# A change to a kernel

A Trainium2 kernel in raw Bass. Each change is traced through the code before it is run; then its result is given, and at the end why.

## The inputs

From the reference program:

~~~python
kernel_name = 'mk_early_fusion_d1_tok_img768_r4_623f56'
~~~

The reference program's inputs, by name, type and shape:

~~~text
x: float32 [32, 3, 112, 112]
txt: float32 [32, 32, 192]
L0_tok_pl_w: float32 [192, 3, 16, 16]
L0_tok_pl_b: float32 [192]
L0_tok_pl_dw: float32 [192, 1, 3, 3]
L0_tok_pl_pw: float32 [192, 192, 1, 1]
L0_tok_pl_pwb: float32 [192]
L0_tok_pg_w1: float32 [192, 768, 1, 1]
L0_tok_pg_b1: float32 [192]
L0_tok_pg_dw: float32 [192, 1, 3, 3]
L0_tok_pg_pw: float32 [192, 192, 1, 1]
L0_tok_pg_pwb: float32 [192]
L0_tok_pg_w2: float32 [192, 192, 1, 1]
L0_tok_pg_b2: float32 [192]
L0_tok_alpha: float32 [1, 192, 1, 1]
L0_tok_f1_dw: float32 [192, 1, 3, 3]
L0_tok_f1_pw: float32 [192, 192, 1, 1]
L0_tok_f1_pwb: float32 [192]
L0_tok_f2_dw: float32 [192, 1, 3, 3]
L0_tok_f2_pw: float32 [192, 192, 1, 1]
L0_tok_f2_pwb: float32 [192]
L0_tok_f3_dw: float32 [192, 1, 3, 3]
L0_tok_f3_pw: float32 [192, 192, 1, 1]
L0_tok_f3_pwb: float32 [192]
L0_tok_ln_g: float32 [192]
L0_tok_ln_b: float32 [192]
L0_tok_cls: float32 [1, 1, 192]
L0_attn_w_norm1: float32 [192]
L0_attn_W_in: float32 [384, 192]
L0_attn_W_gate: float32 [384, 192]
L0_attn_W_xproj: float32 [128, 384]
L0_attn_W_dt: float32 [384, 96]
L0_attn_b_dt: float32 [384]
L0_attn_A_log: float32 [384, 16]
L0_attn_D_skip: float32 [384]
L0_attn_W_out: float32 [192, 384]
L0_attn_w_ffn_norm: float32 [192]
L0_attn_W_up: float32 [512, 192]
L0_attn_W_gate_ffn: float32 [512, 192]
L0_attn_W_down: float32 [192, 512]
L0_ffn_ln1_g: float32 [192]
L0_ffn_ln1_b: float32 [192]
L0_ffn_in_proj_w: float32 [576, 192]
L0_ffn_in_proj_b: float32 [576]
L0_ffn_out_proj_w: float32 [192, 192]
L0_ffn_out_proj_b: float32 [192]
L0_ffn_ln2_g: float32 [192]
L0_ffn_ln2_b: float32 [192]
L0_ffn_router_w: float32 [8, 192]
L0_ffn_router_b: float32 [8]
L0_ffn_w1: float32 [8, 192, 768]
L0_ffn_b1: float32 [8, 768]
L0_ffn_w2: float32 [8, 768, 192]
L0_ffn_b2: float32 [8, 192]
~~~

## The kernel

This version passes the check below. Parts that the changes do not touch are left out, as marked.

~~~python
import itertools
from contextlib import ExitStack
import numpy as np
import concourse.bass as bass
from concourse import mybir
F32 = mybir.dt.float32
BF16 = mybir.dt.bfloat16
I32 = mybir.dt.int32
ALU = mybir.AluOpType
ACT = mybir.ActivationFunctionType
AX = mybir.AxisListType
B = 32
D = 192
HD = D // 2
# ... lines 15 to 17 left out
S = 1 + PATCHES + TXT
# ... lines 19 to 23 left out
    def __init__(self, eng, sem, base=0):
        self.eng, self.sem, self.base, self.n = eng, sem, base, 0
# ... lines 26 to 33 left out
def stack(base, *tensors):
    at = {}
    for name, size in tensors:
        at[name] = base
        base += -(-size // 32) * 32
    return at, base
# ... lines 40 to 55 left out
V_DSKIP = 111
# ... lines 57 to 61 left out
V_N = 125
CH = 4
# ... lines 64 to 76 left out
def tokenizer(nc, ctx, at, ps, H, vec, ident, eye, xcol, w_pl, w_pg, had, pw_mix, w96, vecs, pwb_row, lng_row, lnb_row, cls_row, txt):
    if True:
        def sb(name, shape, dt=F32):
            return nc.alloc_sbuf_tensor_at(name, shape, dt, offset=at[name])
        sems = []
        def sem(name):
            sems.append(ctx.enter_context(nc.semaphore(name)))
            return sems[-1]
# ... lines 85 to 102 left out
        TWO, PAIRS = ROW * GRID + PATCHES, IM // 2
        T0 = P1[0:TWO].rearrange("p k n -> p (k n)")[:, 0:CH * PAIRS * D].rearrange("p (b c) -> p b c", b=CH * PAIRS)
        rows = sb("rows", [TWO, 3, D])
# ... lines 106 to 296 left out
        def scalar(act, tail):
# ... lines 298 to 310 left out
            for k in range(2):
                own.did(act.activation(gate[:, 4 + k:5 + k], vec[0:HD, V_PG_B2 + k:V_PG_B2 + k + 1], ACT.Copy,
                                       scale=gate[:, k:k + 1]))
                n = own.did(act.activation(gate[:, 6 + k:7 + k], vec[0:HD, V_PL_PWB + k:V_PL_PWB + k + 1], ACT.Copy,
                                           scale=gate[:, 2 + k:3 + k]))
# ... lines 316 to 405 left out
        def vector(v, tail):
# ... lines 407 to 444 left out
            def third_sums(c):
                v.wait_ge(s_lr, c + 1)
# ... lines 447 to 473 left out
        def gpsimd(g, tail):
# ... lines 475 to 496 left out
            for w in range(WAVES):
# ... lines 498 to 512 left out
                if 0 <= w - 2 < CH:
# ... lines 514 to 518 left out
                    i.then_inc(s_lr, 1)
# ... lines 520 to 522 left out
        tok = Stage()
        tok.sync, tok.tensor, tok.scalar, tok.vector, tok.gpsimd, tok.sems = sync, tensor, scalar, vector, gpsimd, sems
        tok.s_out, tok.s_cls, tok.s_t0, tok.s_lr, tok.s_sum, tok.s_tapped, tok.s_dwf, tok.s_t1 = s_out, s_cls, s_t0, s_lr, s_sum, s_tapped, s_dwf, s_t1
        return tok
G = 4
N = G * S
ROUNDS = B // G
INNER = 384
NI = INNER // 128
STATE = 16
FFN = 512
NF = FFN // 128
EXPERTS = 8
TILES = B * S * 2 // 128 + EXPERTS - 1
RW = 208
# ... lines 538 to 542 left out
HEADS = 12
DH = 16
DFF = 768
KF = DFF // 128
U32 = mybir.dt.uint32
GROUPS = ((0, 8), (8, 28), (28, 32))
def attention_front(nc, ctx, at, ps, H, vec, ident, w_qk, w_v, w_ao, w_r, rows_c, cst):
    def sb(name, shape, dt=F32):
        return nc.alloc_sbuf_tensor_at(name, shape, dt, offset=at[name])
    def sem(name):
        return ctx.enter_context(nc.semaphore(name))
# ... lines 554 to 561 left out
    s_w = sem("c_w"); s_cst = sem("c_cst"); s_qb = sem("c_qb"); s_x2 = sem("c_x2s"); s_tr = sem("c_tr"); s_x2T = sem("c_x2T")
# ... lines 563 to 565 left out
    def loads(sp):
        for dst, src in ((wqk, w_qk), (wv, w_v), (wao, w_ao), (wr, w_r), (cs, cst)):
            sp.dma_start(dst[:], src).then_inc(s_w, 16)
        sp.dma_start(bro[:], rows_c.rearrange("(a n) -> a n", a=1).broadcast_to([S, 2 * D + EXPERTS])).then_inc(s_w, 16)
    def fills(g):
        g.memset(nh[:], -0.5).then_inc(s_nh, 1)
        g.memset(V[:], 1.0).then_inc(s_cst, 1)
        g.memset(kB[:], 0.0).then_inc(s_cst, 1)
        g.memset(XS[:], 0.0).then_inc(s_cst, 1)
        g.memset(inc[:], 0.0).then_inc(s_cst, 1)
# ... lines 576 to 611 left out
    def scale_bias(act):
        act.activation(qb[:], vec[:, V_QB:V_QB + 3], ACT.Copy, scale=0.25).then_inc(s_qb, 1)
        act.wait_ge(s_qb, 1)
    def keep_rows(act, j, place):
        for k in range(2):
            act.wait_ge(s_tr, j * 2 + (k + 1))
            act.activation(x2T[:, k, :], ps[0:HD, place(f"RT{k}"), 0:N], ACT.Identity, bias=vec[0:HD, V_LN1_B + k:V_LN1_B + k + 1],
                           scale=vec[0:HD, V_LN1_G + k:V_LN1_G + k + 1]).then_inc(s_x2T, 1)
    def keep_queries(act, j, par, place):
        for m_ in range(3):
            act.wait_ge(s_q, j * 3 + (m_ + 1))
            act.activation(qT[:, par, m_, :], ps[:, place(f"Q{m_}"), 0:N], ACT.Identity, bias=qb[:, m_:m_ + 1],
                           scale=0.25).then_inc(s_qT, 1)
# ... lines 625 to 642 left out
    fr.s_w, fr.s_cst, fr.s_x2, fr.s_tr, fr.s_x2T, fr.s_q, fr.s_k, fr.s_qT, fr.s_kT, fr.s_v, fr.s_V, fr.s_r1 = (
        s_w, s_cst, s_x2, s_tr, s_x2T, s_q, s_k, s_qT, s_kT, s_v, s_V, s_r1)
# ... lines 645 to 648 left out
def mamba(nc, ctx, block, at, ps, tok, fr, H, vec, ident, w_zg, w_x, w_dt, a_log, w_o, w_ug, w_dn, onehot, b_d, xs):
    if True:
        def sb(name, shape, dt=F32):
            return nc.alloc_sbuf_tensor_at(name, shape, dt, offset=at[name])
        def sem(name):
# ... lines 654 to 663 stand in the diff
        RING = 4
# ... lines 665 to 676 stand in the diff
        SIDE, SIDE0, BANK_A, BANK_C, BANK_Y = 2, 6, 0, 2, 4
        HALF = NI * N // 2
# ... lines 679 to 700 stand in the diff
        def bank(name):
            return SIDE0 + PLACE[name] % SIDE
        WIDE = {f"{w_}{m}": BANK_Y + (2 * m + k) % 4 for m in range(FFN // 128) for k, w_ in enumerate("GU")}
        WIDE.update(N0=BANK_Y, N1=BANK_Y + 1)
        def is_last(p):
            return isinstance(p, int) and p == ROUNDS - 1
        def wide(name, p):
            return WIDE[name] if is_last(p) else bank(name)
        def program(engine, scan_first, step, pre, post, ending, side_first=False, done=(), late=lambda: None):
# ... lines 710 to 734 left out
        def _(sp):
# ... lines 736 to 744 left out
            for j in range(ROUNDS):
                par = j % 2
                sp.wait_ge(s_Bs, j + 1)
                if j >= 2:
                    sp.wait_ge(s_bx, (j - 1) * STATE)
                sp.dma_start(b_d[par], Bs[:]).then_inc(s_bd, 16)
                sp.wait_ge(s_bd, 16 * (j + 1))
                for g in range(STATE // GROUP):
                    rows = slice(g * GROUP, (g + 1) * GROUP)
                    sp.dma_start(Bb[:, par, rows, :],
                                 b_d[par, rows, :].rearrange("(a s) n -> a s n", a=1).broadcast_to([128, GROUP, N])).then_inc(s_Bb[g], 16)
                if j == 0:
                    sp.wait_ge(tok.s_out[CH - 1], 32)
# ... lines 758 to 760 left out
                    for s_ in tok.sems:
                        sp.sem_clear(s_)
                part = BUCKET_ROWS // ROUNDS
                sp.dma_start(xs[j * part:(j + 1) * part, :].rearrange("(n p) c -> p n c", p=128),
                             zero[:].rearrange("p (a c) -> p a c", a=1).broadcast_to([128, part // 128, RW])).then_inc(s_zf, 16)
            sp.wait_ge(s_dt, ROUNDS)
            sp.wait_ge(s_P3, ROUNDS)
# ... lines 768 to 772 left out
        def _(pe):
            def free(name, mine, other):
                n = PLACE[name]
                side = SIDE_TILES[n][1]
                for back in range(1, len(SIDE_TILES) // SIDE + 1):
# ... lines 778 to 784 stand in the diff
                    if not isinstance(index, int) or index >= 0:
                        pe.wait_ge(s_free, index * per + at)
                    return
            def turn(src, names, done, mine, other):
                for k in range(2):
                    free(names[k], mine, other)
# ... lines 791 to 800 left out
            def step_size(name, m, j, other):
                free(name, j, other)
                pe.matmul(ps[:, bank(name), 0:N], wdt[:, m * 128:(m + 1) * 128], dtin[:], start=True, stop=True).then_inc(s_dtp, 1)
            def pre(j, par, s, other):
                if s == 2:
                    pe.wait_ge(s_hn, j + 1)
                    turn(hn, ("RT0", "RT1"), s_tr, j, other)
                if s in (3, 4, 5):
                    m = s - 3
                    if m == 0:
                        pe.wait_ge(s_cst, 1)
                        pe.wait_ge(s_hT, j * 2 + 2)
                    free(f"RI{m}", j, other)
# ... lines 814 to 825 stand in the diff
                    step_size("D1", 1, j, other)
                if s == 9:
                    step_size("D2", 2, j, other)
            def post(p, par, s, other):
                if s == 1:
                    pe.wait_ge(s_y, p + 1)
                    for h in range(2):
                        free(f"O{h}", p, other)
                        for q in range(2):
                            c = (2 * h + q) * S
                            for k in range(NI):
                                mm = pe.matmul(ps[0:S, bank(f"O{h}"), q * D:(q + 1) * D], y[:, k * N + c:k * N + c + S], wo[:, k, :],
                                               start=k == 0, stop=k == NI - 1)
# ... lines 839 to 851 stand in the diff
                if s == 14:
                    pe.wait_ge(s_av, p * 4 + 4)
                    for h in range(2):
                        if not is_last(p):
                            free(f"N{h}", p, other)
# ... lines 857 to 862 left out
            def spread_c(i, par, t):
                at_least(pe, s_hc, i * STATE + t - 1)
                if t % STATE == 0:
                    pe.wait_ge(s_P3, i + t // STATE + 1)
                pe.matmul(ps[:, BANK_C + t % 2, 0:N], sel[:, t % STATE, :], P3[:, (par + t // STATE) % 2, :],
                          start=True, stop=True).then_inc(s_pc, 1)
            def first():
                pe.wait_ge(tok.s_t0, CH * IM // 4)
                pe.sem_inc(s_left, 1)
# ... lines 872 to 881 stand in the diff
                mm.then_inc(s_ys, 1)
# ... lines 883 to 889 stand in the diff
            EARLY = (2, 3, 4)
            def tail(point):
                for s in {"first gates": (2, 3), "second gates": (4,)}[point]:
# ... lines 893 to 920 left out
        def _(act):
            def keep_turned(dst, names, v_, done, kept, j):
                high = slice(64, 128)
                act.wait_ge(done, j * 2 + 1)
                act.activation(dst[:, 0, :], ps[:, bank(names[0]), 0:N], ACT.Identity, bias=0.0, scale=vec[:, v_:v_ + 1]).then_inc(kept, 1)
# ... lines 926 to 932 left out
            def softplus_in(j, m):
                if isinstance(j, int) and j == 0 and m == 0:
                    act.wait_ge(s_cst, 2)
# ... lines 936 to 944 stand in the diff
            def pre(j, par, s, other):
                if s == 0:
                    if isinstance(j, int) and j == 0:
                        act.wait_ge(s_r1, 1)
                    for q in range(G):
                        h_, b = rows_of(j, q)
                        a = act.activation(hn[:, q, :], h_, ACT.Identity, bias=nb12[:, b], scale=r12[:, b])
                    a.then_inc(s_hn, 1)
                if s == 2:
                    keep_turned(hT, ("RT0", "RT1"), V_H_NORM, s_tr, s_hT, j)
# ... lines 955 to 972 stand in the diff
                if s == 9:
                    softplus_in(j, 2)
                    act.wait_ge(s_xd, j * 3 + 3)
                    act.activation(f2(u[:]), f2(ax[:]), ACT.Exp, scale=-1.0).then_inc(s_u, 1)
                if s == 11 and other is None:
                    logarithm(j)
                if s == 14:
                    if other is not None:
                        act.wait_ge(s_x1, other * 2 + 2)
                    for q in range(G):
                        h_, b = rows_of(j, q)
                        act.activation(xl[:, par, q, :], h_, ACT.Identity, bias=nb1[:, b], scale=r1[:, b]).then_inc(s_xl, 1)
            def post(p, par, s, other):
                if s in (3, 4):
# ... lines 987 to 990 left out
                    if h == 1:
                        act.wait_ge(s_sq, p * G + G)
                        act.activation(ms[:], ss[:], ACT.Copy, bias=1e-6, scale=1.0 / D).then_inc(s_ms, 1)
                if s == 5:
                    act.wait_ge(s_rr, p + 1)
                    for q in range(G):
# ... lines 997 to 1004 stand in the diff
                    if m == 1 and other is not None:
                        logarithm(other)
                    act.wait_ge(s_g, p * 4 + (m + 1))
                    act.activation(th[:, m % 2, :], ps[:, wide(f"G{m}", p), 0:N], ACT.Tanh, scale=0.5).then_inc(s_th, 1)
            def decays(i, par, t):
                for h, parts in ((0, ((0, 0, G, 0), (1, 0, G // 2, N))), (1, ((1, G // 2, G, 0), (2, 0, G, N // 2)))):
                    at_least(act, s_scan, 2 * (i * STATE + t) + (h - 1))
# ... lines 1012 to 1018 left out
                    a.then_inc(s_ab, 1)
            def first():
                act.sem_inc(s_left, 1)
                act.wait_ge(s_A2, 1)
                act.activation(f2(A[:]), f2(A[:]), ACT.Exp).then_inc(s_A, 1)
                act.wait_ge(s_A, 1)
                act.activation(f2(A[:]), f2(A[:]), ACT.Copy, scale=-1.0).then_inc(s_A, 1)
                act.wait_ge(s_A, 2)
# ... lines 1027 to 1041 stand in the diff
                fr.scale_bias(act)
                fr.keep_rows(act, 0, fr.place)
                post(last, 1, 7, None)
                post(last, 1, 10, None)
                post(last, 1, 11, None)
                act.wait_ge(fr.s_cst, 4)
# ... lines 1048 to 1056 left out
        def _(v):
# ... lines 1058 to 1060 left out
            def chunk_stats(c):
                a = slice(c * IM, (c + 1) * IM)
                v.wait_ge(tok.s_out[c], 32)
# ... lines 1064 to 1072 left out
                own.need(own.n)
                v.sem_inc(s_var, 1)
            def pre(j, par, s, other):
                if s in (3, 4, 5):
# ... lines 1077 to 1088 stand in the diff
                    v.wait_ge(s_w1, 1)
                    v.tensor_tensor(f2(ax[:]), f2(u[:]), f2(ax[:]), ALU.subtract).then_inc(s_sp, 1)
                    v.wait_ge(s_sp, 1)
                    v.tensor_tensor(f2(ax[:]), f2(ax[:]), f2(rl[:]), ALU.add).then_inc(s_sp, 1)
                    v.wait_ge(s_sp, 2)
                    v.wait_ge(s_c1, 1)
                    v.wait_ge(tok.s_sum, 8 * 2 * CH)
# ... lines 1096 to 1107 stand in the diff
                    for h in range(2):
                        v.wait_ge(s_o, p * 2 + (h + 1))
                        v.tensor_tensor(x1[:, 2 * h:2 * h + 2, :], xl[:, par, 2 * h:2 * h + 2, :],
                                        ps[0:S, bank(f"O{h}"), 0:2 * D].rearrange("p (j c) -> p j c", j=2), ALU.add).then_inc(s_x1, 1)
                if s in (10, 11, 12, 13):
# ... lines 1113 to 1117 left out
                    v.scalar_tensor_tensor(av[:, m, :], th[:, m % 2, :], 0.5, ps[:, wide(f"U{m}", p), 0:N], ALU.mult, ALU.mult).then_inc(s_av, 1)
# ... lines 1119 to 1125 left out
            def scan(i, t):
                for h in range(2):
                    v.wait_ge(s_ab, 2 * (i * STATE + t) + (h + 1))
                    if h == 0:
                        v.wait_ge(s_bx, i * STATE + (t + 1))
                        at_least(v, s_ys, i * STATE + (t - LONG + 1))
                    c = slice(h * HALF, (h + 1) * HALF)
                    v.tensor_tensor_scan(f2(hs[:, t % LONG])[:, c], ps[:, BANK_A + h, 0:HALF], f2(Bx[:, t % RING])[:, c],
                                         0.0, ALU.mult, ALU.add).then_inc(s_scan, 1)
            def first():
                v.sem_inc(s_left, 1)
                scan(0, 0)
            def step(i, par, s, last):
                v.wait_ge(s_scan, 2 * (i * STATE + s) + 2)
                v.wait_ge(s_pc, i * STATE + (s + 1))
# ... lines 1141 to 1148 stand in the diff
                if point == "last but one taps":
                    v.wait_ge(tok.s_cls, 32)
                    chunk_stats(0)
# ... lines 1152 to 1158 stand in the diff
                if point == "last taps":
# ... lines 1160 to 1165 stand in the diff
            v.sem_inc(s_H, 2)
            pre(0, 0, 6, None)
            v.wait_ge(s_wA, 16)
            v.tensor_scalar(f2(A[:]), f2(A[:]), 80.0, None, ALU.min).then_inc(s_A2, 1)
# ... lines 1170 to 1176 stand in the diff
                post(last, 1, 1, None)
                v.wait_ge(fr.s_r1, 1)
                fr.rows_in(v, 0)
                v.wait_ge(s_H, 2 * ROUNDS)
# ... lines 1181 to 1192 left out
                v.wait_ge(fr.s_cst, 4)
# ... lines 1194 to 1196 left out
        def _(g):
            def chunk_roots(c):
                a = slice(c * IM, (c + 1) * IM)
                g.wait_ge(s_var, c + 1)
                g.tensor_tensor(root[:, :, a], root[:, :, a], nh[:], ALU.pow).then_inc(s_root, 1)
                g.wait_ge(s_root, c + 1)
                g.tensor_tensor(nb[:, :, a], root[:, :, a], negm[:, a].rearrange("p (a b) -> p a b", a=1).broadcast_to([S, 2, IM]),
                                ALU.mult).then_inc(s_r1, 1)
# ... lines 1205 to 1211 stand in the diff
                    g.tensor_scalar(f2(ax[:]), f2(u[:]), 1.0, -1.0, ALU.add, ALU.add).then_inc(s_w1, 1)
                    g.wait_ge(s_w1, j + 1)
                    g.tensor_tensor(f2(ax[:]), f2(u[:]), f2(ax[:]), ALU.subtract).then_inc(s_sp, 1)
                    g.wait_ge(s_sp, j * 2 + 1)
                    g.tensor_tensor(f2(ax[:]), f2(ax[:]), f2(rl[:]), ALU.add).then_inc(s_sp, 1)
                if s == 11:
                    g.wait_ge(s_c1, j + 1)
                    g.wait_ge(s_sp, j * 2 + 2)
                    g.tensor_tensor(f2(dt[:, par]), f2(ax[:]), f2(lnw[:]), ALU.add).then_inc(s_dt, 1)
# ... lines 1221 to 1232 left out
            def inputs(i, par, t):
# ... lines 1234 to 1239 left out
                g.tensor_tensor(Bx[:, t % RING], dtz[:, p],
                                Bb[:, p, t % STATE, :].rearrange("p (a n) -> p a n", a=1).broadcast_to([128, NI, N]),
                                ALU.mult).then_inc(s_bx, 1)
            def first():
                g.wait_ge(tok.s_tapped, CH)
                g.wait_ge(tok.s_dwf[2], CH)
# ... lines 1246 to 1261 left out
            def ending(last):
                g.wait_ge(s_bx, ROUNDS * STATE)
# ... lines 1264 to 1274 left out
FIRST = 12
FULL_ROUNDS = 4
assert (FULL_ROUNDS * G * S * 2 - EXPERTS * 127) // 128 >= FIRST
def attention(nc, ctx, block, at, ps, fr, left, H, out, xs, W1, W2, te, to, ident, vec, w1d, w2d, b2d):
    if True:
        def sb(name, shape, dt=F32):
            return nc.alloc_sbuf_tensor_at(name, shape, dt, offset=at[name])
        def sem(name):
            return ctx.enter_context(nc.semaphore(name))
        mv, r1, r12, nh, wqk, wv, wao, wr, bro, cs = fr.mv, fr.r1, fr.r12, fr.nh, fr.wqk, fr.wv, fr.wao, fr.wr, fr.bro, fr.cs
        kB, V, XS, inc, turned, x2, x2T, qT = fr.kB, fr.V, fr.XS, fr.inc, fr.turned, fr.x2, fr.x2T, fr.qT
        s_w, s_cst, s_x2, s_tr, s_x2T, s_q, s_k, s_qT, s_kT, s_v, s_V, s_r1 = (
# ... lines 1287 to 1305 left out
        s_PTv = sem("c_PTv"); s_av = sem("c_av"); s_rc = sem("c_rc"); s_ao = sem("c_ao"); s_at = sem("c_at"); s_aoT = sem("c_aoT"); s_op = sem("c_op")
# ... lines 1307 to 1322 left out
        def bank(name):
            return SIDE0 + PLACE[name] % 2
# ... lines 1325 to 1335 left out
        def program(engine, step, front, norm=lambda p, par, q: None, route=lambda i, par, q: None):
# ... lines 1337 to 1346 left out
        def _(sp):
# ... lines 1348 to 1358 left out
            sp.dma_start(ex.b2[:], b2d.rearrange("(a e) d -> a e d", a=1).broadcast_to([128, EXPERTS, D])).then_inc(s_b2, 16)
# ... lines 1360 to 1377 left out
        def _(pe):
            pe.wait_ge(s_cst, 4)
# ... lines 1380 to 1382 left out
            def free(name, i):
                n = PLACE[name]
                for k in range(n - 2, n - 2 - len(SIDE_TILES), -2):
                    _, off, s_free, per, at = SIDE_TILES[k]
                    r = i + off if k >= 0 else i - 1 + off
                    if is_round(r):
                        pe.wait_ge(s_free, r * per + at)
                        return
# ... lines 1391 to 1526 left out
        def _(act):
# ... lines 1528 to 1535 left out
            def route(i, par, q):
                if q == 0 and is_round(i - 2):
                    for k in range(2):
                        act.wait_ge(s_nt, (i - 2) * 2 + (k + 1))
                        act.activation(xnT[:, k, :], ps[0:HD, bank(f"NT{k}"), 0:N], ACT.Identity,
                                       bias=vec[0:HD, V_LN2_B + k:V_LN2_B + k + 1],
                                       scale=vec[0:HD, V_LN2_G + k:V_LN2_G + k + 1]).then_inc(s_xnT, 1)
# ... lines 1543 to 1870 left out
def experts(nc, ctx, at, ps, out, W1, W2, te, to, ident, vec, xs, s_s, s_tab, s_b2):
    if True:
        def sb(name, shape, dt=F32):
            return nc.alloc_sbuf_tensor_at(name, shape, dt, offset=at[name])
        def sem(name):
            return ctx.enter_context(nc.semaphore(name))
        xg = sb("xg", [128, 2, RW]); xT = sb("xT", [HD + 1, 2, 2, 128]); hb = sb("hb", [128, 2, DFF])
        hT = sb("hT_", [128, 2, KF, 128]); yb = sb("yb", [128, 2, D]); yt = sb("yt", [128, 4, D]); b2 = sb("b2", [128, EXPERTS, D])
# ... lines 1879 to 1881 left out
        s_cst = sem("e_cst"); s_tx = sem("e_tx"); s_xT = sem("e_xT"); s_h = sem("e_h"); s_ge = sem("e_ge"); s_cp = sem("e_cp")
# ... lines 1883 to 1917 left out
        def tensor(pe):
# ... lines 1919 to 1929 left out
            def up(j, p, e):
                pe.wait_ge(s_xT, j + 1)
                if isinstance(j, int) and j == 0:
                    pe.wait_ge(s_cst, 1)
# ... lines 1934 to 1947 left out
            def down(j, p, e, between):
# ... lines 1949 to 1955 left out
                mm.then_inc(s_y, 1)
# ... lines 1957 to 1994 left out
        def vector(v):
            t = Stage()
            def ones():
                v.memset(xT[HD:HD + 1], 1.0).then_inc(s_cst, 1)
# ... lines 1999 to 2004 left out
            def step(j, p4):
                p = p4 % 2
                e_out = expert(j - 1) if is_tile(j - 1) else None
                if is_tile(j):
                    v.wait_ge(s_ht, j + 1)
                    v.tensor_copy(hT[:, p].rearrange("p (a k) n -> p a (k n)", a=2), ps[:, FLIPPED:FLIPPED + 2, 0:384]).then_inc(s_hT, 1)
# ... lines 2011 to 2014 left out
                if is_tile(j - 1):
                    n = (p4 + 3) % 4
                    v.wait_ge(s_y, j)
# ... lines 2018 to 2055 left out
def _paired(first, second):
    import numpy as np
    first, second = np.asarray(first).T, np.asarray(second).T
# ... lines 2059 to 2079 left out
def _layout(x):
# ... lines 2081 to 2097 left out
    cols += [thirds(t["attn_b_dt"]), thirds(t["attn_D_skip"]), thirds(_heads(bq)), thirds(_heads(bk)), np.arange(128, dtype=f32)[:, None]]
    cols += [_two_thirds(t["attn_w_norm1"]), _two_thirds(t["attn_w_ffn_norm"])]
    a["vecs"] = np.concatenate(cols, axis=1)
    a["pwb_row"], a["lng_row"], a["lnb_row"] = t["tok_f3_pwb"], t["tok_ln_g"], t["tok_ln_b"]
    a["cls_row"] = np.broadcast_to(t["tok_cls"].reshape(1, 192), (32, 192))
    a["txt"] = t["txt"]
# ... lines 2104 to 2116 stand in the diff
    a["w_v"], a["w_ao"], a["w_r"] = rows(wv, 96), rows(t["ffn_out_proj_w"], 96), rows(t["ffn_router_w"], 96)
    a["rows_c"] = np.concatenate([bv, t["ffn_out_proj_b"], t["ffn_router_b"]])
    w1 = np.zeros((97, 2, 8, 768), f32)
    w1[0:96] = t["ffn_w1"].reshape(8, 2, 96, 768).transpose(2, 1, 0, 3)
# ... lines 2121 to 2125 left out
    before = np.triu(np.ones((s, s), f32), 1)
# ... lines 2127 to 2133 left out
def places(base):
    F, NS = 4, 3 * N * 4
    shared, base = stack(-(-base // 32) * 32, ("vec", V_N * F), ("b_id", 128 * F), ("te", (TILES + 1) * F),
                         ("to", (TILES + 1) * F))
    pad, half = PADN * F, NP * 2 * F
    dense = 2 * IM * ROW * GRID * F
    early, over = stack(base, ("wp", 6 * D * F), ("hd", 2 * PIX * F), ("wc", KT * 2 * D * F), ("pwm", 3 * D * F), ("xc", 2 * KT * NP * F),
                        ("D1", 3 * NP * F), ("LS", half), ("G2", half), ("TG", half), ("PF0", 2 * pad), ("PF1", 2 * pad))
# ... lines 2142 to 2149 stand in the diff
    assert early["xc"] <= first["diag"] and first["diag"] + 9 * HD * F <= first["wzg"] and first["wzg"] <= early["D1"]
    assert top <= late["L2"] and first["Bb"] < early["PF0"]
    scan, top = stack(top, ("Bx", 4 * NS))
    assert top <= late["L2"]
    more, top = stack(late["L2"], ("z", 2 * NS), ("P3", 2 * N * 2), ("Pm", N * 2), ("A", NI * STATE * F), ("wo", NI * D * F), ("wdn", NF * D * F))
    assert top <= late["prod"]
    rest, top = stack(late["prod"], ("dt", 2 * NS), ("dtz", 2 * NS), ("xl", 2 * G * D * F))
    assert top <= late["DF0"]
    states, top = stack(top, ("hs", 4 * NS))
    assert top <= late["rows"]
    post, top = stack(top, ("y", NS), ("x1", G * D * F), ("hf", G * D * F), ("hfT", 2 * N * F), ("th", 2 * N * F), ("av", NF * N * F),
# ... lines 2161 to 2166 left out
    front, top = stack(base, ("wqk", 12 * 128 * F), ("wv", 2 * D * F), ("wao", 2 * D * F), ("wr", 2 * EXPERTS * F),
# ... lines 2168 to 2171 left out
    routing, top = stack(top, ("c_x", 2 * D * F), ("ao", 2 * D * F), ("aoT", 4 * S * F), ("XN", 2 * G * D * F),
# ... lines 2173 to 2177 left out
    top = max(top, first["Bb"])
    heads, top = stack(top, ("c_inc", EXPERTS * (G + 1) * F), ("kB", 24 * N * F), ("XS", 2 * G * RW * F))
    assert top <= scan["Bx"]
    heads2, top = stack(top, ("E", 2 * HEADS * S * F), ("PT", 2 * HEADS * S * F))
    w_experts, end = stack(top, ("W1", 2 * EXPERTS * DFF * F), ("W2", KF * EXPERTS * D * F))
    tiles, top = stack(heads["kB"], ("xg", 2 * RW * F), ("xT", 4 * 128 * F), ("yb", 2 * D * F), ("yt", 4 * D * F), ("b2", EXPERTS * D * F),
                       ("tail", 4 * (EXPERTS + 1) * F), ("dest", 4 * F))
    assert top <= heads["kB"] + 12 * N * F
    tiles2, top = stack(heads["kB"] + 12 * N * F, ("hb", 2 * DFF * F), ("hT_", 2 * KF * 128 * F), ("XS2", G * RW * F))
    assert top <= heads["XS"]
    table_, top = stack(front["wqk"], ("XS3", G * RW * F), ("c_le2", (TILES + 1 - FIRST) * EXPERTS * F))
    assert top <= front["wv"]
    table1, top = stack(front["c_stats"], ("c_le1", FIRST * EXPERTS * F), ("c_fl", EXPERTS * F), ("c_t1", EXPERTS * F))
# ... lines 2191 to 2195 left out
def program(nc, io):
    xs = nc.dram_tensor("buckets", (BUCKET_ROWS, RW), F32, kind="Internal").ap()
    b_d = nc.dram_tensor("b_rows", (2, STATE, N), F32, kind="Internal").ap()
    with nc.sbuf_tensor("H", [S, B, D], F32) as H:
        with ExitStack() as ctx, ExitStack() as tok_ctx:
            ps = ctx.enter_context(nc.psum_tensor("ps", [128, 8, BANK], F32))
            at = places(nc.sbuf_base)
            vec = nc.alloc_sbuf_tensor_at("vec", [128, V_N], F32, offset=at["vec"])
            ident = nc.alloc_sbuf_tensor_at("b_id", [128, 128], F32, offset=at["b_id"])
            tok = tokenizer(nc, tok_ctx, at, ps, H, vec, ident, io["eye"], io["xcol"], io["w_pl"], io["w_pg"], io["had"], io["pw_mix"],
# ... lines 2206 to 2216 left out
def kernel(**inputs):
# ... lines 2218 to 2221 left out
    io = {name: nc.dram_tensor(f"in_{name}", a.shape, mybir.dt.from_np(a.dtype), kind="ExternalInput").ap()
          for name, a in arrays.items()}
    io["out"] = nc.dram_tensor("out_0", (128 + B * S, D), F32, kind="ExternalOutput").ap()
# ... lines 2225 to 2227 left out
~~~

## The check

Each version is built for the chip and then run in the instruction-level simulator with its race detector on. The run must end, and the outputs must be finite and agree with the reference within bounds. A version can fail by a data race, a semaphore race, a deadlock, NaN or inf, wrong values, a read of memory that it has not written, or a refusal by the build. The simulator fills memory that was never written with NaN and refuses most reads of bytes that still belong to an earlier tile.

## Change 1, to the kernel above

~~~diff
--- before.py
+++ after.py
@@ -654,10 +654,10 @@
             return ctx.enter_context(nc.semaphore(name))
         mv = sb("b_mv", [S, B, 2]); root = sb("b_root", [S, 2, B]); nb = sb("b_nb", [S, 2, B]); negm = sb("b_negm", [S, B])
         st = sb("b_st", [S, IM, 6]); r1, r12, nb1, nb12 = root[:, 0, :], root[:, 1, :], nb[:, 0, :], nb[:, 1, :]
-        wzg = sb("wzg", [128, 3, INNER]); wx = sb("wx", [128, NI, 192]); wdt = sb("wdt", [HD, INNER])
+        wzg = sb("wzg", [128, 3, INNER]); wx = sb("wx", [128, NI, 128]); wdt = sb("wdt", [HD, INNER])
         wo = sb("wo", [128, NI, D]); wug = sb("wug", [128, 3, FFN]); wdn = sb("wdn", [128, NF, D])
         A = sb("A", [128, NI, STATE])
-        oh = sb("oh", [HD, 2 * STATE]); sel = sb("sel", [HD, STATE, 128], BF16)
+        oh = sb("oh", [128, 2 * STATE]); sel = sb("sel", [128, STATE, 128], BF16)
         zero = sb("b_zero", [128, RW])
         s_w = sem("b_w"); s_wA = sem("b_wA"); s_wo = sem("b_wo"); s_wug = sem("b_wug"); s_cst = sem("b_cst"); s_zero = sem("b_zs"); s_zf = sem("b_zf")
         s_own = sem("b_own"); s_left = sem("b_left"); s_var = sem("b_var"); s_root = sem("b_roots"); s_nh = sem("b_nhs"); nh = sb("b_nh", [S, 2, IM])
@@ -665,12 +665,12 @@
         LONG = 4
         AHEAD = 3
         xl = sb("xl", [S, 2, G, D]); hn = sb("hn", [S, G, D]); hT = sb("hT", [128, 2, N])
-        sg = sb("sg", [128, NI, N]); z = sb("z", [128, 2, NI * N]); dtin = sb("dtin", [HD, N])
-        P3 = sb("P3", [HD, 2, N], BF16); Pm = sb("Pm", [32, N], BF16); R = sb("R", [64, N]); Bs = sb("Bs", [STATE, N])
+        sg = sb("sg", [128, 2, N]); z = sb("z", [128, 2, NI * N]); dtin = sb("dtin", [HD, N])
+        P3 = sb("P3", [128, 2, N], BF16); Pm = sb("Pm", [32, N], BF16); R = sb("R", [32, N]); Bs = sb("Bs", [STATE, N])
         rl = sb("rl", [128, NI, N]); ax = sb("ax", [128, NI, N]); u = sb("u", [128, NI, N]); lnw = sb("lnw", [128, NI, N])
         dt = sb("dt", [128, 2, NI, N]); dtz = sb("dtz", [128, 2, NI, N])
         Bb = sb("Bb", [128, 2, STATE, N]); Bx = sb("Bx", [128, RING, NI, N])
-        hs = sb("hs", [128, LONG, NI, N])
+        hs = sb("hs", [128, LONG, NI, N]); skip = sb("skip", [128, NI, 128])
         y = sb("y", [128, NI * N]); x1 = sb("x1", [S, G, D]); hf = sb("hf", [S, G, D]); hfT = sb("hfT", [128, 2, N])
         th = sb("th", [128, 2, N]); av = sb("av", [128, NF, N])
         ss = sb("b_ss", [S, G]); ms = sb("b_ms", [S, G]); rr = sb("b_rr", [S, G])
@@ -679,22 +679,22 @@
         GROUP = 4
         s_A = sem("b_A"); s_A2 = sem("b_A2"); s_r1 = sem("b_r1s")
         s_hn = sem("b_hn"); s_tr = sem("b_tr"); s_hT = sem("b_hT"); s_gt = sem("b_gt"); s_zi = sem("b_zi")
-        s_sg = sem("b_sg"); s_z = sem("b_z"); s_xp = [sem("b_xp0"), sem("b_xp1")]; s_dtin = sem("b_dtin"); s_hi = sem("b_hi")
+        s_sg = sem("b_sg"); s_z = sem("b_z"); s_xp = sem("b_xp"); s_dtin = sem("b_dtin"); s_hi = sem("b_hi")
         s_Bs = sem("b_Bs"); s_bd = sem("b_bd"); s_Bb = [sem(f"b_Bb{g}") for g in range(STATE // GROUP)]
         s_R = sem("b_Rs"); s_mid = sem("b_mid"); s_P3 = sem("b_P3"); s_dtp = sem("b_dtp"); s_xd = sem("b_xd"); s_u = sem("b_u")
         s_w1 = sem("b_w1"); s_c1 = sem("b_c1"); s_sp = sem("b_sp"); s_dt = sem("b_dt"); s_dtz = sem("b_dtz"); s_pc = sem("b_pc")
-        s_ab = sem("b_ab"); s_bx = sem("b_bx"); s_scan = sem("b_scan"); s_hc = sem("b_hc"); s_ys = sem("b_ys"); s_y = sem("b_y")
+        s_ab = sem("b_ab"); s_bx = sem("b_bx"); s_scan = sem("b_scan"); s_hc = sem("b_hc"); s_ys = sem("b_ys"); s_skip = sem("b_skip"); s_y = sem("b_y")
         s_o = sem("b_o"); s_x1 = sem("b_x1"); s_sq = sem("b_sqs"); s_ms = sem("b_mss"); s_rr = sem("b_rr2"); s_hf = sem("b_hf"); s_tr2 = sem("b_tr2")
         s_hfT = sem("b_hfT"); s_g = sem("b_g"); s_up = sem("b_up"); s_th = sem("b_th"); s_tv = sem("b_tv"); s_av = sem("b_av"); s_dn = sem("b_dn")
         s_H = sem("b_H"); s_xl = sem("b_xl"); s_add = sem("b_add")
+        PIECES = ((0, 0, 0, N), (0, 1, N, HALF), (1, 1, HALF, 2 * N), (1, 2, 2 * N, 3 * N))
         def f2(t):
             return t.rearrange("p a b -> p (a b)")
-        NONE = (None, 2, None, 0, 0)
         SIDE_TILES = [("O0", 0, s_x1, 2, 1), ("O1", 0, s_x1, 2, 2), ("RT0", 1, s_hT, 2, 1), ("RT1", 1, s_hT, 2, 2),
                       ("RG0", 1, s_z, 3, 1), ("RI0", 1, s_z, 3, 1), ("RG1", 1, s_z, 3, 2), ("RI1", 1, s_z, 3, 2),
-                      ("RG2", 1, s_z, 3, 3), ("RI2", 1, s_z, 3, 3), ("X1", 1, s_R, 1, 1), ("X0", 1, s_dtin, 1, 1),
+                      ("RG2", 1, s_z, 3, 3), ("RI2", 1, s_z, 3, 3), ("X", 1, s_R, 1, 1),
                       ("PT0", 0, s_hfT, 2, 1), ("PT1", 0, s_hfT, 2, 2), ("D0", 1, s_xd, 3, 1), ("D1", 1, s_xd, 3, 2),
-                      ("D2", 1, s_xd, 3, 3), NONE, ("G0", 0, s_av, 4, 1), ("U0", 0, s_av, 4, 1),
+                      ("D2", 1, s_xd, 3, 3), ("G0", 0, s_av, 4, 1), ("U0", 0, s_av, 4, 1),
                       ("G1", 0, s_av, 4, 2), ("U1", 0, s_av, 4, 2), ("G2", 0, s_av, 4, 3), ("U2", 0, s_av, 4, 3),
                       ("G3", 0, s_av, 4, 4), ("U3", 0, s_av, 4, 4), ("N0", 0, s_H, 2, 3), ("N1", 0, s_H, 2, 4)]
         PLACE = {t[0]: n for n, t in enumerate(SIDE_TILES)}
@@ -778,7 +778,7 @@
                     k = n - SIDE * back
                     _, kind, s_free, per, at = SIDE_TILES[k]
                     index = mine if kind == side else other
-                    if kind == 2 or index is None:
+                    if index is None:
                         continue
                     if k < 0:
                         index = index - 1
@@ -814,12 +814,11 @@
                     pair((bank(f"RG{m}"), bank(f"RI{m}")), wzg, hT, m, (s_gt, s_zi))
                 if s == 6:
                     pe.wait_ge(s_z, j * 3 + 3)
-                    for n in (1, 0):
-                        free(f"X{n}", j, other)
-                        for k in range(NI):
-                            mm = pe.matmul(ps[0:HD, bank(f"X{n}"), 0:N], wx[:, k, n * 96:(n + 1) * 96], z[:, par, k * N:(k + 1) * N],
-                                           start=k == 0, stop=k == NI - 1)
-                        mm.then_inc(s_xp[n], 1)
+                    free("X", j, other)
+                    for k in range(NI):
+                        mm = pe.matmul(ps[:, bank("X"), 0:N], wx[:, k, :], z[:, par, k * N:(k + 1) * N],
+                                       start=k == 0, stop=k == NI - 1)
+                    mm.then_inc(s_xp, 1)
                 if s == 8:
                     pe.wait_ge(s_dtin, j + 1)
                     step_size("D0", 0, j, other)
@@ -839,13 +838,15 @@
                         mm.then_inc(s_o, 1)
                 if s == 7:
                     pe.wait_ge(s_hf, p + 1)
+                    if other is not None:
+                        pe.wait_ge(s_dtin, other + 1)
                     turn(hf, ("PT0", "PT1"), s_tr2, p, other)
                 if s in (10, 11, 12, 13):
                     m = s - 10
                     if m == 0:
                         pe.wait_ge(s_hfT, p * 2 + 2)
                     if not is_last(p):
-                        free(f"G{m}", p, other)
+                        free(f"U{m}", p, other)
                     elif m >= 2:
                         pe.wait_ge(s_av, p * 4 + (m - 1))
                     pair((wide(f"G{m}", p), wide(f"U{m}", p)), wug, hfT, m, (s_g, s_up))
@@ -872,10 +873,15 @@
                 pe.wait_ge(s_cst, 3)
                 spread_c(0, 0, 0)
                 spread_c(0, 0, 1)
-            def add_y(i, s):
+            def add_y(i, par, s):
                 pe.wait_ge(s_hc, i * STATE + (s + 1))
                 if s == 0:
                     at_least(pe, s_y, i)
+                if s == STATE - 1:
+                    if isinstance(i, int) and i == 0:
+                        pe.wait_ge(s_skip, 1)
+                    for h, m, a, b in PIECES:
+                        pe.matmul(ps[:, BANK_Y + h, a - h * HALF:b - h * HALF], skip[:, m, :], z[:, par, a:b], start=False, stop=False)
                 for h in range(2):
                     mm = pe.matmul(ps[:, BANK_Y + h, 0:HALF], ident[:], f2(hs[:, s % LONG])[:, h * HALF:(h + 1) * HALF],
                                    start=s == 0, stop=s == STATE - 1)
@@ -883,7 +889,7 @@
             def step(i, par, s, last):
                 if not last or s + 2 < STATE:
                     spread_c(i, par, s + 2)
-                add_y(i, s)
+                add_y(i, par, s)
             def late():
                 pe.wait_ge(s_wo, 32)
                 pe.wait_ge(s_wug, 16)
@@ -936,9 +942,6 @@
                 act.wait_ge(s_dtp, j * 3 + (m + 1))
                 act.activation(rl[:, m, :], ps[:, bank(f"D{m}"), 0:N], ACT.Relu, bias=vec[:, V_B_DT + m:V_B_DT + m + 1])
                 act.activation(ax[:, m, :], ps[:, bank(f"D{m}"), 0:N], ACT.Abs, bias=vec[:, V_B_DT + m:V_B_DT + m + 1]).then_inc(s_xd, 1)
-            def step_in(j):
-                act.wait_ge(s_xp[0], j + 1)
-                act.activation(dtin[:], ps[0:HD, bank("X0"), 0:N], ACT.Copy).then_inc(s_dtin, 1)
             def logarithm(j):
                 act.wait_ge(s_u, j + 1)
                 act.activation(f2(lnw[:]), f2(u[:]), ACT.Ln, bias=1.0).then_inc(s_c1, 1)
@@ -955,18 +958,19 @@
                 if s in (3, 4, 5):
                     m = s - 3
                     act.wait_ge(s_gt, j * 3 + (m + 1))
-                    act.activation(sg[:, m, :], ps[:, bank(f"RG{m}"), 0:N], ACT.Tanh, scale=0.5).then_inc(s_sg, 1)
+                    if m == 2:
+                        act.wait_ge(s_z, j * 3 + 1)
+                    act.activation(sg[:, m % 2, :], ps[:, bank(f"RG{m}"), 0:N], ACT.Tanh, scale=0.5).then_inc(s_sg, 1)
                 if s == 6:
-                    act.wait_ge(s_xp[1], j + 1)
+                    act.wait_ge(s_xp, j + 1)
+                    act.activation(P3[96:128, par, :], ps[96:128, bank("X"), 0:N], ACT.Copy).then_inc(s_hi, 1)
                     at_least(act, s_bd, j * 16)
-                    act.activation(Bs[:], ps[0:STATE, bank("X1"), 0:N], ACT.Copy).then_inc(s_Bs, 1)
-                    act.activation(P3[:, par, :], ps[0:HD, bank("X1"), 0:N], ACT.Copy).then_inc(s_hi, 1)
+                    act.activation(Bs[:], ps[96:96 + STATE, bank("X"), 0:N], ACT.Copy).then_inc(s_Bs, 1)
+                    act.activation(dtin[:], ps[0:HD, bank("X"), 0:N], ACT.Copy).then_inc(s_dtin, 1)
                 if s == 7:
-                    if other is None:
-                        step_in(j)
                     act.wait_ge(s_R, j + 1)
-                    act.activation(P3[32:64, par, :], R[32:64, :], ACT.Copy)
-                    act.activation(Pm[:], R[0:32, :], ACT.Copy).then_inc(s_mid, 1)
+                    act.activation(P3[32:64, par, :], R[:], ACT.Copy)
+                    act.activation(Pm[:], R[:], ACT.Copy).then_inc(s_mid, 1)
                 if s == 8:
                     softplus_in(j, 0)
                     softplus_in(j, 1)
@@ -997,8 +1001,6 @@
                         a = act.activation(hf[:, q, :], x1[:, q, :], ACT.Copy, scale=rr[:, q:q + 1])
                     a.then_inc(s_hf, 1)
                 if s == 7:
-                    if other is not None:
-                        step_in(other)
                     keep_turned(hfT, ("PT0", "PT1"), V_HF_NORM, s_tr2, s_hfT, p)
                 if s in (10, 11, 12, 13):
                     m = s - 10
@@ -1027,15 +1029,26 @@
                 act.wait_ge(s_cst, 3)
                 decays(0, 0, 0)
                 decays(0, 0, 1)
+            def drain(p):
+                act.wait_ge(s_ys, p * STATE + STATE)
+                act.activation(y[:].rearrange("p (a n) -> p a n", a=2), ps[:, BANK_Y:BANK_Y + 2, 0:HALF], ACT.Copy).then_inc(s_y, 1)
             def step(i, par, s, last):
+                if s == 0 and (not isinstance(i, int) or i > 0):
+                    drain(i - 1)
                 if not last or s + 2 < STATE:
                     decays(i, par, s + 2)
+                if s == 3 and isinstance(i, int) and i == 0:
+                    act.wait_ge(s_bx, 1)
+                    for m in range(NI):
+                        a = act.activation(skip[:, m, :], ident[:], ACT.Copy, scale=vec[:, V_DSKIP + m:V_DSKIP + m + 1])
+                    a.then_inc(s_skip, 1)
             def late():
                 act.wait_ge(s_r1, CH)
             def tail(point):
                 for s in {"first gates": (0, 2, 3), "second gates": (4,)}[point]:
                     pre(0, 0, s, None)
             def ending(last):
+                drain(last)
                 post(last, 1, 3, None)
                 post(last, 1, 4, None)
                 post(last, 1, 5, None)
@@ -1077,12 +1090,11 @@
                     m = s - 3
                     v.wait_ge(s_sg, j * 3 + (m + 1))
                     v.wait_ge(s_zi, j * 3 + (m + 1))
-                    v.scalar_tensor_tensor(z[:, par, m * N:(m + 1) * N], sg[:, m, :], 1.0, ps[:, bank(f"RI{m}"), 0:N],
+                    v.scalar_tensor_tensor(z[:, par, m * N:(m + 1) * N], sg[:, m % 2, :], 1.0, ps[:, bank(f"RI{m}"), 0:N],
                                            ALU.add, ALU.mult).then_inc(s_z, 1)
                 if s == 6:
-                    x_ = ps[:, bank("X1"), 0:N]
                     v.wait_ge(s_hi, j + 1)
-                    v.tensor_tensor(R[:], x_[0:64], P3[0:64, par, :], ALU.subtract).then_inc(s_R, 1)
+                    v.tensor_tensor(R[:], ps[96:128, bank("X"), 0:N], P3[96:128, par, :], ALU.subtract).then_inc(s_R, 1)
                 if s == 10 and isinstance(j, int) and j == 0:
                     v.wait_ge(s_u, 1)
                     v.tensor_scalar(f2(ax[:]), f2(u[:]), 1.0, -1.0, ALU.add, ALU.add).then_inc(s_w1, 1)
@@ -1096,12 +1108,6 @@
                     v.tensor_tensor(f2(dt[:, par]), f2(ax[:]), f2(lnw[:]), ALU.add).then_inc(s_dt, 1)
                     v.wait_ge(s_dt, 1)
                     v.tensor_tensor(f2(dtz[:, par]), f2(dt[:, par]), z[:, par, :], ALU.mult).then_inc(s_dtz, 1)
-            def drain(p, par):
-                v.wait_ge(s_ys, p * STATE + STATE)
-                for h, m, a, b in ((0, 0, 0, N), (0, 1, N, HALF), (1, 1, HALF, 2 * N), (1, 2, 2 * N, 3 * N)):
-                    n = v.scalar_tensor_tensor(y[:, a:b], z[:, par, a:b], vec[:, V_DSKIP + m:V_DSKIP + m + 1],
-                                               ps[:, BANK_Y + h, a - h * HALF:b - h * HALF], ALU.mult, ALU.add)
-                n.then_inc(s_y, 1)
             def post(p, par, s, other):
                 if s == 1:
                     v.wait_ge(s_xl, (p + 1) * G)
@@ -1141,8 +1147,6 @@
                 v.tensor_tensor(hs[:, s % LONG], hs[:, s % LONG],
                                 ps[:, BANK_C + s % 2, 0:N].rearrange("p (a n) -> p a n", a=1).broadcast_to([128, NI, N]),
                                 ALU.mult).then_inc(s_hc, 1)
-                if s == 0 and (not isinstance(i, int) or i > 0):
-                    drain(i - 1, 1 - par)
                 if not last or s + 1 < STATE:
                     scan(i, s + 1)
             def tail(point):
@@ -1152,7 +1156,7 @@
                     v.wait_ge(s_w, 64)
                     v.tensor_scalar(wzg[:, 1, :], wzg[:, 1, :], 0.5, None, ALU.mult)
                     v.tensor_scalar(wzg[64:128, 2, :], wzg[64:128, 2, :], 0.5, None, ALU.mult).then_inc(s_cst, 1)
-                    v.tensor_copy(sel[:], oh[:, STATE:2 * STATE].rearrange("p (s a) -> p s a", a=1).broadcast_to([HD, STATE, 128])).then_inc(s_cst, 1)
+                    v.tensor_copy(sel[:], oh[:, STATE:2 * STATE].rearrange("p (s a) -> p s a", a=1).broadcast_to([128, STATE, 128])).then_inc(s_cst, 1)
                 if point == "last wave":
                     v.wait_ge(tok.s_lr, CH - 1)
                     pre(0, 0, 3, None)
@@ -1160,6 +1164,8 @@
                     pre(0, 0, 4, None)
                 if point == "last rows":
                     v.wait_ge(tok.s_t0, CH * IM // 4)
+                    v.wait_ge(tok.s_lr, CH)
+                    v.memset(P3[64:96], 0.0)
                     v.memset(ps[:, BANK_A:BANK_A + 2, :], 0.0).then_inc(s_cst, 1)
                     pre(0, 0, 5, None)
             tok.vector(v, tail)
@@ -1170,7 +1176,6 @@
             for c in range(1, CH):
                 chunk_stats(c)
             def ending(last):
-                drain(last, 1)
                 post(last - 1, 0, 14, None)
                 post(last - 1, 0, 15, None)
                 fr.stats(v, own, 0)
@@ -1205,7 +1210,7 @@
             def pre(j, par, s, other):
                 if s == 7:
                     g.wait_ge(s_mid, j + 1)
-                    g.tensor_tensor(P3[0:32, par, :], R[0:32, :], Pm[:], ALU.subtract).then_inc(s_P3, 1)
+                    g.tensor_tensor(P3[0:32, par, :], R[:], Pm[:], ALU.subtract).then_inc(s_P3, 1)
                 if s in (10, 11) and isinstance(j, int) and j == 0:
                     return
                 if s == 10:
@@ -2104,13 +2109,13 @@
     rows = lambda w, p: w.T.reshape(-1, p, w.shape[0]).transpose(1, 0, 2)
     a["w_zg"] = _paired(t["attn_W_gate"], t["attn_W_in"])
     wx = t["attn_W_xproj"]
-    a["w_x"] = rows(np.concatenate([wx[0:96]] + [wx[96:128]] * 3), 128)
+    a["w_x"] = rows(wx, 128)
     a["w_dt"] = t["attn_W_dt"].T
     a["a_log"] = t["attn_A_log"].reshape(3, 128, 16).transpose(1, 0, 2)
     a["w_o"] = rows(t["attn_W_out"], 128)
     a["w_ug"] = _paired(t["attn_W_gate_ffn"], t["attn_W_up"])
     a["w_dn"] = rows(t["attn_W_down"], 128)
-    a["onehot"] = np.tile(np.eye(32, dtype=f32), (3, 1))
+    a["onehot"] = np.eye(32, dtype=f32)[np.arange(128) % 32] * (np.arange(128) // 32 != 2).astype(f32)[:, None]
     a["eye"] = np.eye(128, dtype=f32)
     wq, wk, wv = t["ffn_in_proj_w"].reshape(3, 192, 192)
     a["w_qk"] = rows(np.concatenate([_heads(wq), _heads(wk)]), 96).reshape(96, 2, 6, 128)
@@ -2142,8 +2147,8 @@
     late, end = stack(over, ("PF2", 2 * pad), ("L2", CH * half), ("R2", half), ("prod", PRODUCTS * NP * F), ("DF0", dense),
                       ("DF1", dense), ("DF2", dense), ("wf", 8 * D * F), ("rows", 3 * D * F), ("gate", 8 * F), ("st", IM * 6 * F),
                       ("mv", B * 2 * F), ("ve", B * F), ("rs", B * F), ("nh", B * F), ("P1", 3 * pad))
-    first, top = stack(base, ("rl", NS), ("ax", NS), ("u", NS), ("lnw", NS), ("hn", G * D * F), ("hT", 2 * N * F), ("sg", NS),
-                       ("dtin", N * F), ("R", N * F), ("Bs", N * F), ("wzg", 4 * INNER * F), ("wx", NI * 192 * F), ("wdt", INNER * F),
+    first, top = stack(base, ("rl", NS), ("ax", NS), ("u", NS), ("lnw", NS), ("hn", G * D * F), ("hT", 2 * N * F), ("sg", 2 * N * F), ("skip", NI * 128 * F),
+                       ("dtin", N * F), ("R", N * F), ("Bs", N * F), ("wzg", 4 * INNER * F), ("wx", NI * 128 * F + 544), ("wdt", INNER * F),
                        ("sel", STATE * 128 * 2), ("Bb", 2 * STATE * N * F))
     first["oh"] = first["rl"]
     first["diag"] = -(-first["dtin"] // 64) * 64
~~~

### Trace

1. The hunks in order.
- Tiles: `wx` becomes 128 wide. `oh`, `sel` and `P3` become 128 partitions, `sg` two slots, `R` 32 partitions. `skip` and `s_skip` are new, and `s_xp` becomes one semaphore.
- Side tiles: `X1`, `X0` and `NONE` become one `X`; `free` loses its kind-2 skip.
- PE: one projection into `X`; a wait on `s_dtin` before `turn(hf...)`; `free(f"U{m}")`; `add_y` adds four skip matmuls at the last state.
- ACT: `step_in` is gone, step 6 is reordered, `sg` is indexed `m % 2`, and `drain` and the `skip` fill are added.
- DVE: `R` is taken from partitions 96:128, `drain` is removed, and `P3[64:96]` is cleared.
- Pool: full `R`. Host: `w_x` and `onehot`. Places: `sg`, `skip` and `wx` sizes.

2. Side banks. New places are RG2 8, RI2 9, X 10, PT0 11, PT1 12, D0 13, D1 14, D2 15, G0 16, U0 17, ..., N0 24, N1 25. With `SIDE0 + PLACE % 2`, X is bank 6, PT0 7, PT1 6, D0 7, D1 6, D2 7, G0 6, U0 7. The length is 26, still even, so negative `k` keeps the bank. X follows RG2: the PE has waited `s_z, j * 3 + 3`, and each `s_z` comes after the matching `s_sg`. PT0 follows RI2 (`s_z`). D0 follows PT0 and D1 follows PT1 (`s_hfT`). D2 follows D0 (`s_xd` 1).

3. Does PT1 overwrite X while ACT still reads it? `free("PT1")` waits only for `s_R`, but `pe.wait_ge(s_dtin, other + 1)` precedes it. `dtin` is the last ACT read of X and ACT is strict FIFO, so `P3` and `Bs` are read too. With `other` None, D1 comes after `pe.wait_ge(s_dtin, j + 1)` at step 8. For G0 and U0, `free("U0")` asks for D2 (`s_xd` 3), which also covers D1 in the bank of G0. Later pairs share one `s_av` count. Closed.

4. X values. `rows(wx, 128)` gives [128, 3, 128], so output rows 0:96 are the step input, 96:112 are B and 112:128 are C. ACT reads 96:112 for `Bs` and 0:96 for `dtin`, which match. The high part lies at 96:128, the middle at 32:64, the low at 0:32. `onehot` repeats the identity every 32 rows and is zero for block 2. `sel` takes columns 16:32, so the sum is high + middle + low of C. Rows 64:96 multiply by zero but the matmul reads them all the same, so they must be written: the simulator refuses most reads of bytes that still belong to an earlier tile. `v.memset(P3[64:96], 0.0)` covers both parities, and the next memset raises `s_cst` to 3, which the PE awaits before `spread_c`.

5. Does that memset hit live tokenizer data? `P3` lies past `z` from `late["L2"]`. The memset waits `tok.s_t0` and `tok.s_lr, CH`, the latter a stronger bound than the `CH - 1` used before `z` is first written there. The full reader list of `L2` is left out.

6. Two engines on X. ACT issues `P3[96:128...]` with `s_hi`, then the `Bs` read of 96:112. DVE waits `s_hi, j + 1` and reads 96:128 of the same bank. Nothing orders the `Bs` read against the DVE read. They only read, so no data depends on their order. The Trainium skill's PSUM page, however, says two engines on one bank and quadrant collide on silicon, reads against reads included. The former order put `Bs` ahead of `s_hi`. The `dtin` read is in quadrants 0 to 2 and is harmless. This stays open: no byte is written in conflict, but it is a genuine silicon hazard. A detector that counts read pairs would report it.

7. The operands of `R`: both inputs start at 96 with 32 partitions, output at 0. `R` is reused only after `s_P3` of the previous round reaches `spread_c` and then `s_xp`. Engines and memories are legal: Pool touches only SBUF.

8. `sg` slots: m=2 reuses slot 0 after `act.wait_ge(s_z, j * 3 + 1)`. The next round's m=0 and m=1 follow new `s_gt` matmuls, issued after the PE waited `s_z, j * 3 + 3`. Closed.

9. The skip matmuls. Pieces cover 0:N and N:HALF in bank 4, HALF:2N and 2N:3N in bank 5, with m = 0, 1, 1, 2. The `start` of s=0 set all these columns, so `start=False` accumulates. A diagonal of `V_DSKIP` times `z` equals the removed multiply-add. `skip` is written at ACT step 3 of round 0 with `s_skip` on the last write, and the PE waits for it at s=15 of round 0. Count 1 suffices afterwards.

10. Is `z` rewritten too early? The PE reads parity `i` at (i, 15). DVE writes that parity in round i+1, steps 3 to 5, after `s_zi` from a later PE matmul. The Trainium skill's TensorE page states that matmuls complete in program order. Closed.

11. `drain` on ACT. Round 1, step 0 waits `s_ys` 16; a middle round 4 waits 64; the ending waits 128. `add_y` increments once per state, so these match. `s_y` rises once per drain, and the PE waits `at_least(pe, s_y, i)` and `p + 1`. Is there a cycle? ACT (i,0) needs PE (i-1,15), which needs `s_hc` of (i-1,15). DVE gets there with decays issued at ACT steps 14 and 15 and earlier. Decay (i,2) is needed only for `scan(i, 2)`, after the drain. No cycle. `y` is overwritten only after `s_ys` of the next round, past the PE's step-1 reads. Banks 4 and 5 are reused by `WIDE` after `s_y`.

12. Space. `sg` shrinks by 4N bytes, `skip` adds 1536, and `wx` goes from 2304 to 2080. The net is 1312 - 4N, which is zero at N = 328, so the 544 pad appears to hold `wdt`, `sel` and `Bb` in place. `dtin` and `wzg` move by about 224 bytes. Is `skip` overlaid late? It is read until (7, 15), and the `front` layout is left out, so an early fill over it cannot be settled. The early fill waits `s_bx` 1, which follows Pool's `tok.s_tapped` and `tok.s_dwf[2]`.

13. Weighing. Counts, values, PSUM reuse and lifetimes close. The riskiest new access is the skip matmul's read of `z`, closed by in-order PE completion before `s_zi`. What remains is the read pair on X, which alters no data, and the unseen front layout above `skip`. A pass is forecast with moderate confidence; a bank conflict or overlay race is the next likeliest result.

Verdict before the run: it passes the check (chance of passing: 60 in 100).

### Result

The version failed with a data race.

~~~text
PsumBankConflict: PSUM bank conflict (core 0): DVE READ(ps) and the earlier Activation READ(ps) both use PSUM bank 6, partitions 96-127, and nothing orders them: the earlier instruction is Activation instruction #171 and engine DVE is only synchronized with Activation instructions through #170.
Prior Instruction I-1899 : ACT Activation out=[dt.float32@Bs_123_set:[[328, 16], [1, 328]]] in=[dt.float32@ps_set+396288:[[4096, 16], [1, 328]], 0, 1, 0] func=ActivationFunctionType.Copy  update:S[b_Bs]++1
Current Instruction I-4145 : DVE TensorTensor wait:S[b_hi]>=1 out=[dt.float32@R_122_set:[[328, 32], [1, 328]]] in=[dt.float32@ps_set+396288:[[4096, 32], [1, 328]], dt.bfloat16@P3_120_set+62976:[[656, 32], [1, 328]]] op=AluOpType.subtract  update:S[b_Rs]++1
~~~

## Trying a fix

Step 6 found this. Activation #171 is the `Bs` read of partitions 96-111 in bank 6; `s_hi` fires on #170, the `P3[96:128]` copy, so DVE's read for `R` is unordered against #171. Putting `Bs` ahead of `P3` makes `s_hi` cover both reads without another wait.

~~~diff
--- before.py
+++ after.py
@@ -964,7 +964,7 @@
                 if s == 6:
                     act.wait_ge(s_xp, j + 1)
-                    act.activation(P3[96:128, par, :], ps[96:128, bank("X"), 0:N], ACT.Copy).then_inc(s_hi, 1)
                     at_least(act, s_bd, j * 16)
                     act.activation(Bs[:], ps[96:96 + STATE, bank("X"), 0:N], ACT.Copy).then_inc(s_Bs, 1)
+                    act.activation(P3[96:128, par, :], ps[96:128, bank("X"), 0:N], ACT.Copy).then_inc(s_hi, 1)
                     act.activation(dtin[:], ps[0:HD, bank("X"), 0:N], ACT.Copy).then_inc(s_dtin, 1)
                 if s == 7:
~~~

`s_hi` now follows both ACT reads of quadrant 3; the later `dtin` read touches only partitions 0-95. Counts and tile sizes stay the same. `s_hi` now also comes after the `s_bd` wait, but that wait concerns the previous round's copy, so no cycle arises, as in the original order. The remaining risk is a second fault that this one hid, such as an overlay of `skip` or the early `P3[64:96]` memset. Chance of passing: 80 in 100.

The patched version passed the check.

The pass confirms that order between the two reads was the fault the check reported, and that no second report lay behind it; the patched version was not run on a chip. The patch cures the race and keeps all else of the change. It gives up the early `s_hi`: the DVE subtract now also follows the `s_bd` wait and the `Bs` copy. A DVE wait on `s_Bs` would order it likewise.

## Why change 1 failed

The deciding rule is that two engines must not be in one PSUM bank and quadrant unordered, reads against reads included. The message applies it, and the Trainium skill's PSUM page states it: it measured error 1004 and mostly wrong data for colliding ScalarE and VectorE reads, so a chip would be harmed whenever the two overlap. Before the change, the copy carrying `s_hi` came after the `Bs` copy, so one wait covered both.

The trace in hindsight. Step 6 found the exact pair and the lost order ("The former order put `Bs` ahead of `s_hi`"), but held that the two "only read, so no data depends on their order". The page it cited says that colliding readers mostly get wrong data. Step 13 repeated "alters no data" and forecast a pass, although step 6 itself said that a detector that counts read pairs would report it. The unordered pair was established from printed lines and should have decided the case.

Step 11 is loose: the decays for state 15 of a round are issued at ACT step 13, by `decays(i, par, s + 2)`; those of steps 14 and 15 serve the next round. Its conclusion of no cycle stands.

Step 12's sum holds: at N = 328, -1312 + 1536 - 224 is 0. Its possible overlay of `skip` was never established as a fault. The patched version keeps that same layout and met no such report in the simulator.

To carry over. When one engine's accesses to PSUM are reordered, check for each bank and quadrant shared with another engine that some wait still orders every pair of accesses, in either direction. If the other engine goes second, the increment that it waits on must sit on the last access that has to come first, on a later compute instruction of the same engine, or behind a wait or an explicit drain that covers that access; a bare `sem_inc` or nop after it is not enough. Two unordered accesses by different engines there are a conflict, even when both only read.
